# Deformable attention and binary convolution: tap-row sums joined in pairs before the output projection, and the opening order of projections, logits and positions rearranged

A Trainium2 kernel in raw Bass, reviewed for correctness before it was run.

## The reference

~~~python
import numpy as np
import jax
import jax.numpy as jnp
def _softmax(x, axis=-1):
    return jax.nn.softmax(x, axis=axis)
def _gelu(x):
    return jax.nn.gelu(x, approximate=True)
def _silu(x):
    return jax.nn.silu(x)
def _sigmoid(x):
    return jax.nn.sigmoid(x)
def _layernorm(x, axis=-1, eps=1e-05):
    m = jnp.mean(x, axis=axis, keepdims=True)
    v = jnp.var(x, axis=axis, keepdims=True)
    return (x - m) / jnp.sqrt(v + eps)
def _scatter_add(tgt, idx, src, axis=0):
    return tgt.at[idx].add(src)
def _segment_sum(src, seg, n):
    return jax.ops.segment_sum(src, seg, n)
kernel_name = 'mk_conv_seq_d2_conv_nchw256_r4_748b8f'
def setup_inputs(seed: int=0):
    np.random.seed(seed)
    _w = jnp.asarray
    def _rec_inputs():
        import jax
        import jax.numpy as jnp
        _gk = jax.random.key(seed)
        x = -0.0003929 + 0.9999 * jax.random.normal(jax.random.fold_in(_gk, 1), (4, 64, 32, 32), jnp.float32)
        return x
    x = _rec_inputs()
    def _L0_conv_setup():
        import jax, jax.numpy as jnp
        import numpy as np
        HEADS, LEVELS, POINTS = (8, 1, 4)
        key = jax.random.key(seed)
        ks = jax.random.split(key, 6)
        B, C, H, W = (4, 64, 32, 32)
        s = 0.02
        return {'x': jax.random.normal(ks[0], (B, C, H, W), jnp.float32), 'W_value': jax.random.normal(ks[1], (C, C), jnp.float32) * s, 'b_value': jnp.zeros((C,), jnp.float32), 'W_off': jax.random.normal(ks[2], (C, HEADS * LEVELS * POINTS * 2), jnp.float32) * s, 'b_off': jnp.zeros((HEADS * LEVELS * POINTS * 2,), jnp.float32), 'W_attn': jax.random.normal(ks[3], (C, HEADS * LEVELS * POINTS), jnp.float32) * s, 'b_attn': jnp.zeros((HEADS * LEVELS * POINTS,), jnp.float32), 'W_out': jax.random.normal(ks[4], (C, C), jnp.float32) * s, 'b_out': jnp.zeros((C,), jnp.float32)}
    _L0_conv_all = _L0_conv_setup()
    _L0_conv_in = {k: v for k, v in _L0_conv_all.items() if k in ('W_value', 'b_value', 'W_off', 'b_off', 'W_attn', 'b_attn', 'W_out', 'b_out')}
    del _L0_conv_all
    def _L1_conv_setup():
        import jax, jax.numpy as jnp
        import numpy as np
        from jax import lax
        N, C, H, W = (32, 64, 56, 56)
        K = 3
        BN_EPS = 1e-05
        def _binary_activation(x):
            sq = x * x
            o1 = jnp.where(x < -1.0, -1.0, sq + 2.0 * x)
            o2 = jnp.where(x < 0.0, o1, -sq + 2.0 * x)
            o3 = jnp.where(x < 1.0, o2, 1.0)
            return lax.stop_gradient(jnp.sign(x) - o3) + o3
        def _binarize_weights(w):
            scale = lax.stop_gradient(jnp.mean(jnp.abs(w), axis=(1, 2, 3), keepdims=True))
            cw = jnp.clip(w, -1.0, 1.0)
            return lax.stop_gradient(scale * jnp.sign(w) - cw) + cw
        key = jax.random.key(seed)
        ks = jax.random.split(key, 3)
        x = jax.random.normal(ks[0], (N, C, H, W), dtype=jnp.float32)
        conv_w = jax.random.uniform(ks[1], (C, C, K, K), dtype=jnp.float32) * 0.001
        return {'x': x, 'move0_bias': jnp.zeros((1, C, 1, 1), jnp.float32), 'conv_w': conv_w, 'bn_gamma': jnp.ones((C,), jnp.float32), 'bn_beta': jnp.zeros((C,), jnp.float32), 'move1_bias': jnp.zeros((1, C, 1, 1), jnp.float32), 'prelu_a': jnp.full((C,), 0.25, jnp.float32), 'move2_bias': jnp.zeros((1, C, 1, 1), jnp.float32)}
    _L1_conv_all = _L1_conv_setup()
    _L1_conv_in = {k: v for k, v in _L1_conv_all.items() if k in ('move0_bias', 'conv_w', 'bn_gamma', 'bn_beta', 'move1_bias', 'prelu_a', 'move2_bias')}
    del _L1_conv_all
    return {'x': x, 'L0_conv_W_value': _L0_conv_in['W_value'], 'L0_conv_b_value': _L0_conv_in['b_value'], 'L0_conv_W_off': _L0_conv_in['W_off'], 'L0_conv_b_off': _L0_conv_in['b_off'], 'L0_conv_W_attn': _L0_conv_in['W_attn'], 'L0_conv_b_attn': _L0_conv_in['b_attn'], 'L0_conv_W_out': _L0_conv_in['W_out'], 'L0_conv_b_out': _L0_conv_in['b_out'], 'L1_conv_move0_bias': _L1_conv_in['move0_bias'], 'L1_conv_conv_w': _L1_conv_in['conv_w'], 'L1_conv_bn_gamma': _L1_conv_in['bn_gamma'], 'L1_conv_bn_beta': _L1_conv_in['bn_beta'], 'L1_conv_move1_bias': _L1_conv_in['move1_bias'], 'L1_conv_prelu_a': _L1_conv_in['prelu_a'], 'L1_conv_move2_bias': _L1_conv_in['move2_bias']}
def reference(x, L0_conv_W_value, L0_conv_b_value, L0_conv_W_off, L0_conv_b_off, L0_conv_W_attn, L0_conv_b_attn, L0_conv_W_out, L0_conv_b_out, L1_conv_move0_bias, L1_conv_conv_w, L1_conv_bn_gamma, L1_conv_bn_beta, L1_conv_move1_bias, L1_conv_prelu_a, L1_conv_move2_bias):
    import jax
    import jax.numpy as jnp
    def _L0_conv_ref(x, W_value, b_value, W_off, b_off, W_attn, b_attn, W_out, b_out):
        import jax, jax.numpy as jnp
        import numpy as np
        HEADS, LEVELS, POINTS = (8, 1, 4)
        B, C, H, W = x.shape
        d = C // HEADS
        Nq = H * W
        q = x.reshape(B, C, Nq).transpose(0, 2, 1)
        v = (q @ W_value + b_value).reshape(B, Nq, HEADS, d)
        vflat = v.transpose(0, 2, 3, 1)
        off = (q @ W_off + b_off).reshape(B, Nq, HEADS, LEVELS, POINTS, 2)
        attn = jax.nn.softmax((q @ W_attn + b_attn).reshape(B, Nq, HEADS, LEVELS * POINTS), axis=-1)
        attn = attn.reshape(B, Nq, HEADS, POINTS)
        gy, gx = jnp.meshgrid(jnp.linspace(0.0, 1.0, H), jnp.linspace(0.0, 1.0, W), indexing='ij')
        ref = jnp.stack((gx, gy), axis=-1).reshape(1, Nq, 1, 1, 2)
        norm = jnp.array([W, H], jnp.float32)
        loc = ref + off[:, :, :, 0, :, :] / norm
        ix = loc[..., 0] * W - 0.5
        iy = loc[..., 1] * H - 0.5
        x0f, y0f = (jnp.floor(ix), jnp.floor(iy))
        wx1, wy1 = (ix - x0f, iy - y0f)
        x0, y0 = (x0f.astype(jnp.int32), y0f.astype(jnp.int32))
        def gather(xi, yi):
            valid = ((xi >= 0) & (xi < W) & (yi >= 0) & (yi < H)).astype(jnp.float32)
            idx = jnp.clip(yi, 0, H - 1) * W + jnp.clip(xi, 0, W - 1)
            idx = idx.transpose(0, 2, 1, 3).reshape(B, HEADS, 1, Nq * POINTS)
            g = jnp.take_along_axis(vflat, idx, axis=3)
            m = valid.transpose(0, 2, 1, 3).reshape(B, HEADS, 1, Nq * POINTS)
            return g * m
        def wshape(w):
            return w.transpose(0, 2, 1, 3).reshape(B, HEADS, 1, Nq * POINTS)
        sampled = gather(x0, y0) * wshape((1 - wx1) * (1 - wy1)) + gather(x0 + 1, y0) * wshape(wx1 * (1 - wy1)) + gather(x0, y0 + 1) * wshape((1 - wx1) * wy1) + gather(x0 + 1, y0 + 1) * wshape(wx1 * wy1)
        aw = attn.transpose(0, 2, 1, 3).reshape(B, HEADS, 1, Nq, POINTS)
        out = (sampled.reshape(B, HEADS, d, Nq, POINTS) * aw).sum(-1)
        out = out.transpose(0, 3, 1, 2).reshape(B, Nq, C)
        out = out @ W_out + b_out + q
        return out.transpose(0, 2, 1).reshape(B, C, H, W)
    def _L1_conv_ref(x, move0_bias, conv_w, bn_gamma, bn_beta, move1_bias, prelu_a, move2_bias):
        import jax, jax.numpy as jnp
        import numpy as np
        from jax import lax
        N, C, H, W = (32, 64, 56, 56)
        K = 3
        BN_EPS = 1e-05
        def _binary_activation(x):
            sq = x * x
            o1 = jnp.where(x < -1.0, -1.0, sq + 2.0 * x)
            o2 = jnp.where(x < 0.0, o1, -sq + 2.0 * x)
            o3 = jnp.where(x < 1.0, o2, 1.0)
            return lax.stop_gradient(jnp.sign(x) - o3) + o3
        def _binarize_weights(w):
            scale = lax.stop_gradient(jnp.mean(jnp.abs(w), axis=(1, 2, 3), keepdims=True))
            cw = jnp.clip(w, -1.0, 1.0)
            return lax.stop_gradient(scale * jnp.sign(w) - cw) + cw
        out = _binary_activation(x + move0_bias)
        bw = _binarize_weights(conv_w)
        y = lax.conv_general_dilated(out, bw, window_strides=(1, 1), padding=((1, 1), (1, 1)), dimension_numbers=('NCHW', 'OIHW', 'NCHW'))
        mean = jnp.mean(y, axis=(0, 2, 3), keepdims=True)
        var = jnp.var(y, axis=(0, 2, 3), keepdims=True)
        g = bn_gamma.reshape(1, -1, 1, 1)
        b = bn_beta.reshape(1, -1, 1, 1)
        y = (y - mean) * (g / jnp.sqrt(var + BN_EPS)) + b
        y = y + x
        y = y + move1_bias
        a = prelu_a.reshape(1, -1, 1, 1)
        y = jnp.where(y >= 0.0, y, a * y)
        return y + move2_bias
    def _gn(v, G=32, eps=1e-05):
        B_, C_, H_, W_ = v.shape
        g = v.reshape(B_, G, C_ // G, H_, W_)
        m = jnp.mean(g, axis=(2, 3, 4), keepdims=True)
        s = jnp.var(g, axis=(2, 3, 4), keepdims=True)
        return ((g - m) / jnp.sqrt(s + eps)).reshape(v.shape)
    def _ln_c(v, eps=1e-06):
        m = jnp.mean(v, axis=1, keepdims=True)
        s = jnp.var(v, axis=1, keepdims=True)
        return (v - m) / jnp.sqrt(s + eps)
    def _ln_t(v, eps=1e-05):
        m = jnp.mean(v, axis=-1, keepdims=True)
        s = jnp.var(v, axis=-1, keepdims=True)
        return (v - m) / jnp.sqrt(s + eps)
    def _to_tokens(v):
        B_, C_, H_, W_ = v.shape
        return v.reshape(B_, C_, H_ * W_).transpose(0, 2, 1)
    def _from_tokens(t, like):
        B_, C_, H_, W_ = like.shape
        return t.transpose(0, 2, 1).reshape(B_, C_, H_, W_)
    x = _L0_conv_ref(x, L0_conv_W_value, L0_conv_b_value, L0_conv_W_off, L0_conv_b_off, L0_conv_W_attn, L0_conv_b_attn, L0_conv_W_out, L0_conv_b_out)
    x = _L1_conv_ref(x, L1_conv_move0_bias, L1_conv_conv_w, L1_conv_bn_gamma, L1_conv_bn_beta, L1_conv_move1_bias, L1_conv_prelu_a, L1_conv_move2_bias)
    return x
_drawn_inputs = setup_inputs
def setup_inputs(seed=0):
    import zlib
    import numpy as np
    out = dict(_drawn_inputs(seed))
    spreads = {'L0_conv_b_value': (0.0, 0.1),
     'L0_conv_b_off': (0.0, 0.1),
     'L0_conv_b_attn': (0.0, 0.51),
     'L0_conv_b_out': (0.0, 0.1),
     'L1_conv_move0_bias': (0.0, 0.1),
     'L1_conv_bn_gamma': (1.0, 0.2),
     'L1_conv_bn_beta': (0.0, 0.1),
     'L1_conv_move1_bias': (0.0, 0.1),
     'L1_conv_prelu_a': (0.25, 0.2),
     'L1_conv_move2_bias': (0.0, 0.1)}
    factors = {'L0_conv_W_attn': 4.667, 'L1_conv_conv_w': 8.0}
    for name, (base, spread) in spreads.items():
        noise = np.random.default_rng([zlib.crc32(name.encode()), seed]).standard_normal(out[name].shape)
        drawn = base * np.exp(spread * noise) if base else spread * noise
        out[name] = jnp.asarray(drawn.astype(out[name].dtype))
    for name, factor in factors.items():
        out[name] = (out[name] * factor).astype(out[name].dtype)
    return out
~~~

## The kernel before

This version passed the check below.

~~~python
from contextlib import ExitStack
import numpy as np
import concourse.bass as bass
from concourse import mybir
F32 = mybir.dt.float32
BF16 = mybir.dt.bfloat16
I32 = mybir.dt.int32
ALU = mybir.AluOpType
ACT = mybir.ActivationFunctionType
AX = mybir.AxisListType
B, C, H, W = 4, 64, 32, 32
HEADS, POINTS = 8, 4
HD = C // HEADS
HP = HEADS * POINTS
NQ = H * W
PAIR = 2
G = B // PAIR
P = PAIR * C
YH = 2
RH = H // YH
HALF = RH * W
NCH = HALF // P
TAPS = 4
NT = TAPS * TAPS
TAP0 = -2
VP = W + TAPS
CP = W + 2
K = 3
BN_EPS = 1e-5
p_bv, p_bo, p_move0, p_gamma, p_beta, p_move1, p_prelu, p_move2 = range(8)
p_off = 8
p_att = p_off + 2
NPRM = p_att + HP
def constants():
    j = np.arange(W)
    second = (j >= W // 2).astype(np.float64)
    pos = np.linspace(0.0, 1.0, W) * W - 0.5 - j - second
    sel = np.zeros((P, P), np.float32)
    for g in range(G):
        for i in range(PAIR):
            for h in range(HEADS):
                row = g * C + i * HP + h * POINTS
                sel[row:row + POINTS, i * C + h * HD:i * C + (h + 1) * HD] = 1.0
    eye = np.eye(C)
    avg = np.block([[eye, eye], [eye, eye]]) * 0.5
    diff = np.block([[eye, -eye], [-eye, eye]]) * 0.5
    rows = [pos, j + second, -j, [-(TAP0 + k) for k in range(TAPS)], [0.5, -1.5]]
    rows = np.tile(np.concatenate(rows)[None], (P, 1))
    return np.concatenate([rows, sel, np.eye(P), avg, diff], 1).astype(np.float32)
c_pos, c_abs, c_neg = 0, W, 2 * W
c_tap = 3 * W
c_mid = c_tap + TAPS
c_sel = c_mid + 2
c_eye = c_sel + P
c_avg = c_eye + P
c_dif = c_avg + P
NCONST = c_dif + P
def deformable_attention_then_binary_conv(nc, x, const, w_in, w_out, params, w_conv, w_abs, out):
    ctx = ExitStack()
    with ctx:
        def sb(name, shape, dt=F32):
            return ctx.enter_context(nc.sbuf_tensor(name, shape, dt))
        def sem(name):
            return ctx.enter_context(nc.semaphore(name))
        xs = sb("xs", [P, G, NQ])
        cst = sb("cst", [P, NCONST])
        win = sb("win", [P, 3 * PAIR * HP + P])
        wp = win[:, 0:3 * PAIR * HP].rearrange("p (k n) -> p k n", k=3)
        wv = win[:, 3 * PAIR * HP:]
        wo = sb("wo", [P, P])
        ones = sb("ones", [P, P])
        prm = sb("prm", [P, NPRM])
        wcf = sb("wcf", [P, K * K * C])
        wab = sb("wab", [P, K * K * C])
        wcb = sb("wcb", [P, K * K, P], BF16)
        vpad = sb("vpad", [P, G, VP, VP])
        u = sb("u", [P, 2, YH, HALF])
        tab = sb("tab", [P, 3, HALF])
        hat = sb("hat", [P, 2, 2 * TAPS, HALF])
        ay = sb("ay", [P, 2, TAPS, HALF])
        lsub = sb("lsub", [P, YH, HALF])
        ex = sb("ex", [P, YH, HALF])
        prob = sb("prob", [P, YH, HALF])
        lmax = sb("lmax", [P, YH, HALF // POINTS])
        lsum = sb("lsum", [P, YH, HALF // POINTS])
        lrec = sb("lrec", [P, YH, HALF // POINTS])
        a = sb("a", [P, TAPS, HALF])
        PR = 8
        prod = sb("prod", [P, PR, G, HALF])
        sum2 = sb("sum2", [P, 2, 2, G, HALF])
        sum4 = sb("sum4", [P, 2, G, HALF])
        over = sb("over", [P, 2 * YH])
        overt = sb("overt", [P, 2, HALF])
        overs = sb("overs", [P, 2, HALF])
        flag = sb("flag", [1, 2])
        flagi = sb("flagi", [1, 1], I32)
        x1 = sb("x1", [P, G, NQ])
        sg = sb("sg", [P, G, CP, CP], BF16)
        wabs = sb("wabs", [P, K * K * C])
        bns = sb("bns", [P, G * YH, 6])
        mv = sb("mv", [P, 2])
        st = sb("st", [P, 16])
        spare = prod[:].rearrange("p r g n -> p (r g n)")
        def share(i, n, of=spare):
            return of[:, i * NQ:(i + n) * NQ]
        zz, zr, zq, res = (share(2 * i, 2).rearrange("p (g n) -> p g n", g=G) for i in range(4))
        gxy = share(0, 2).rearrange("p (d n) -> p d n", d=2)
        gt = share(2, 2).rearrange("p (d n) -> p d n", d=2)
        gatt, gay, ga = share(4, 1), share(5, 1), share(6, 1)
        gacc = share(0, 2, sum2[:].rearrange("p m j g n -> p (m j g n)")).rearrange("p (g n) -> p g n", g=G)
        bank = [ctx.enter_context(nc.psum_tensor(f"bank{i}", [P, HALF], F32)) for i in range(8)]
        ps_out = [[bank[0], bank[1]], [bank[2], bank[3]]]
        ps_w = [[bank[4], bank[5]], [bank[6], bank[7]]]
        ps_y = [[bank[4], bank[5]], [bank[6], bank[7]]]
        ps_v = [[bank[2], bank[1]], [bank[0], bank[3]]]
        ps_off = [[bank[4], bank[5]], [bank[0], bank[1]]]
        ps_log = [bank[6], bank[7]]
        ps_att = [bank[2], bank[3]]
        ps_flag = bank[2]
        s_x = [sem(f"x_in{yh}") for yh in range(YH)]
        s_cst = sem("const_in")
        s_win = sem("weights_in")
        s_prm = sem("params_in")
        s_late = sem("late_weights_in")
        s_zero = sem("memsets_done")
        s_off = sem("offsets_ready")
        s_log = sem("logits_ready")
        s_v = sem("values_ready")
        s_vp = sem("values_stored")
        s_u = sem("positions_ready")
        s_abs = sem("abs_ready")
        s_hat = sem("hats_ready")
        s_exp = sem("exp_ready")
        s_max = sem("max_ready")
        s_sub = sem("sub_ready")
        s_sum = sem("sums_ready")
        s_rec = sem("recips_ready")
        s_prob = sem("probs_ready")
        s_att = sem("probs_turned")
        s_ay = sem("ay_ready")
        s_a = sem("tap_weights_ready")
        s_ap = sem("last_tap_weights_ready")
        s_w = sem("spread_ready")
        s_p = sem("products_ready")
        s_s2 = sem("pair_sums_ready")
        s_s4 = sem("row_sums_ready")
        s_o = sem("projected")
        s_ov1 = sem("over_abs")
        s_ov = sem("over_ready")
        s_last = sem("last_pair_sums_ready")
        s_fps = sem("flag_summed")
        s_f1 = sem("flag_steps")
        s_flag = sem("flag_ready")
        s_x1 = sem("x1_ready")
        s_sg = sem("signs_ready")
        s_wc = sem("conv_weights_ready")
        s_wab = sem("abs_weights_ready")
        s_pre = sem("bn_constants")
        s_y = sem("conv_ready")
        s_bns = sem("bn_stats_done")
        s_mv = sem("bn_aggregated")
        s_pair = sem("bn_paired")
        s_st = sem("bn_steps")
        s_sd = sem("bn_root")
        s_k = sem("bn_scale_ready")
        s_z = sem("z_ready")
        s_r = sem("relu_ready")
        s_q = sem("line_ready")
        s_res = sem("result_ready")
        s_done = sem("stored")
        s_ga = sem("g_weights_ready")
        s_gw = sem("g_spread_ready")
        s_gt = sem("g_probs_turned")
        s_gd = sem("g_steps")
        s_gc = sem("g_accumulated")
        s_go = sem("g_projected")
        s_gx = sem("g_x1_ready")
        s_gs = sem("g_signs_ready")
        def chunk(t, g, yh):
            return t[:, g, yh * HALF:(yh + 1) * HALF]
        def rows(ap):
            return ap.rearrange("p (y x) -> p y x", x=W)
        def along(ap, d):
            n = ap.shape[1]
            return ap.unsqueeze(1).to_broadcast([P, RH, n]) if d == 0 else ap.unsqueeze(2).to_broadcast([P, n, W])
        def sel_of(g):
            return cst[g * C:(g + 1) * C, c_sel:c_sel + P]
        def v_window(g, yh, ky, kx):
            y0 = yh * RH + ky + yh
            r = vpad[:, g, y0:y0 + RH, kx:kx + W + 1]
            return bass.AP(r.tensor, r.offset, [r.ap[0], [VP, RH], [W // 2 + 1, 2], [1, W // 2]])
        def by_col_half(ap):
            return ap.rearrange("p (y a x) -> p y a x", a=2, x=W // 2)
        block = ctx.enter_context(nc.Block())
        @block.sync
        def _(sp):
            for yh in range(YH):
                for g in range(G):
                    src = x[PAIR * g:PAIR * (g + 1)].rearrange("b c h w -> (b c) (h w)")
                    sp.dma_start(chunk(xs, g, yh), src[:, yh * HALF:(yh + 1) * HALF]).then_inc(s_x[yh], 16)
                if yh == 0:
                    sp.dma_start(cst[:], const).then_inc(s_cst, 16)
            sp.dma_start(wo[:], w_out).then_inc(s_late, 16)
            sp.dma_start(wcf[:], w_conv).then_inc(s_late, 16)
            sp.dma_start(wab[:], w_abs).then_inc(s_late, 16)
            n = 0
            for yh in range(YH):
                for g in range(G):
                    n += 1
                    sp.wait_ge(s_res, n)
                    dst = out[PAIR * g:PAIR * (g + 1)].rearrange("b c h w -> (b c) (h w)")
                    sp.dma_start(dst[:, yh * HALF:(yh + 1) * HALF], chunk(res, g, yh)).then_inc(s_done, 16)
            sp.wait_ge(s_done, 16 * G * YH)
        @block.tensor
        def _(pe):
            def offsets(yh):
                for d in range(2):
                    for g in range(G):
                        mm = pe.matmul(ps_off[yh][d][g * C:(g + 1) * C, :], wp[:, d, :], chunk(xs, g, yh), start=True, stop=True)
                    mm.then_inc(s_off, 1)
            def logits_bias(yh):
                pe.matmul(ps_log[yh][:], ones[0:1, :], prm[0:1, p_att:p_att + HP].unsqueeze(1).to_broadcast([1, HALF // HP, HP]),
                          start=True, stop=False, skip_group_check=True)
            def logits(yh):
                for n in range(NCH):
                    for g in range(G):
                        at = n * P + g * C
                        q = yh * HALF + n * P
                        mm = pe.matmul(ps_log[yh][:, at:at + C], xs[:, g, q:q + P], wp[:, 2, :], start=False,
                                       stop=(n == NCH - 1 and g == G - 1), skip_group_check=True)
                mm.then_inc(s_log, 1)
            def values(yh):
                for g in range(G):
                    pe.matmul(ps_v[yh][g][:], wv, chunk(xs, g, yh), start=True, stop=True).then_inc(s_v, 1)
            def turn(yh):
                pe.wait_ge(s_prob, yh + 1)
                for n in range(NCH):
                    mm = pe.transpose(ps_att[yh][:, n * P:(n + 1) * P], prob[:, yh, n * P:(n + 1) * P], cst[:, c_eye:c_eye + P])
                mm.then_inc(s_att, 1)
            def spread(t):
                if t % TAPS == TAPS - 1:
                    pe.wait_ge(s_ap, t // TAPS + 1)
                else:
                    pe.wait_ge(s_a, t + 1 - t // TAPS)
                for g in range(G):
                    if t >= 2:
                        pe.wait_ge(s_p, 2 * (t - 2) + g + 1)
                    pe.matmul(ps_w[t % 2][g][:], sel_of(g), a[g * C:(g + 1) * C, t % TAPS, :], start=True, stop=True).then_inc(s_w, 1)
            def project(m):
                yh, ky = divmod(m, TAPS)
                pe.wait_ge(s_s4, m + 1)
                if m == 0:
                    pe.wait_ge(s_late, 48)
                    pe.wait_ge(s_u, 4)
                if m == TAPS:
                    pe.wait_ge(s_ay, 2 * TAPS)
                    pe.wait_ge(s_f1, 1)
                for g in range(G):
                    mm = pe.matmul(ps_out[yh][g][:], wo[:], sum4[:, m % 2, g, :], start=(ky == 0), stop=(ky == TAPS - 1))
                mm.then_inc(s_o, 1)
            def project_last(j):
                for g in range(G):
                    pe.wait_ge(s_last, G * j + g + 1)
                    mm = pe.matmul(ps_out[1][g][:], wo[:], sum2[:, 1, j, g, :], start=False, stop=(j == 1))
                    if j == 1:
                        mm.then_inc(s_o, 1)
            def convolve(yh, g, taps):
                for k in taps:
                    y0, x0 = yh * RH + k // K, k % K
                    mm = pe.matmul(ps_y[yh][g][:], wcb[:, k, :], sg[:, g, y0:y0 + RH, x0:x0 + W],
                                   start=(k == 0), stop=(k == K * K - 1))
                if taps[-1] == K * K - 1:
                    mm.then_inc(s_y, 1)
            def convolve_above():
                for g in range(G):
                    convolve(0, g, range(0, 2 * K))
            pe.wait_ge(s_zero, 1)
            for n in range(2):
                pe.matmul(bank[5][:], ones[:], ones[:].unsqueeze(1).to_broadcast([P, HALF // P, P]), start=True, stop=True)
            pe.wait_ge(s_prm, 16)
            logits_bias(0)
            pe.wait_ge(s_win, 16)
            pe.wait_ge(s_x[0], 32)
            logits(0)
            offsets(0)
            pe.wait_ge(s_x[1], 32)
            values(0)
            pe.wait_ge(s_cst, 16)
            pe.wait_ge(s_vp, 1)
            turn(0)
            values(1)
            logits_bias(1)
            logits(1)
            for t in range(NT * YH):
                if t == 0:
                    pe.wait_ge(s_u, 2)
                if t == 1:
                    pe.wait_ge(s_sub, 2)
                spread(t)
                if t == 1:
                    pe.wait_ge(s_vp, 4)
                    offsets(1)
                if t == 8:
                    turn(1)
                if t == 12:
                    pe.wait_ge(s_ov, 4)
                    pe.wait_ge(s_ay, TAPS)
                    pe.matmul(ps_flag[0:1, 0:4], ones[:, 0:1], over[:], start=True, stop=True).then_inc(s_fps, 1)
                if t % TAPS == TAPS - 1 and t > TAPS:
                    project(t // TAPS - 1)
            project_last(0)
            pe.wait_ge(s_wc, 2)
            pe.wait_ge(s_sg, 2)
            pe.wait_ge(s_p, 2 * (NT * YH - 1))
            convolve_above()
            project_last(1)
            pe.wait_ge(s_flag, 1)
            beyond = pe.value_load(flagi[0:1, 0:1], min_val=0, max_val=1)
            with pe.If(beyond > 0):
                pe.wait_ge(s_x1, 4)
                for n in range(2 * NCH):
                    mm = pe.transpose(bank[n // NCH][:, (n % NCH) * P:(n % NCH + 1) * P],
                                      prob[:, n // NCH, (n % NCH) * P:(n % NCH + 1) * P], cst[:, c_eye:c_eye + P])
                mm.then_inc(s_gt, 1)
                with pe.Fori(0, NQ) as key:
                    pe.wait_ge(s_ga, key + 1)
                    for g in range(G):
                        for yh in range(YH):
                            mm = pe.matmul(bank[4 + 2 * yh + g][:], sel_of(g), ga[g * C:(g + 1) * C, yh * HALF:(yh + 1) * HALF],
                                           start=True, stop=True)
                    mm.then_inc(s_gw, 1)
                pe.wait_ge(s_gc, 1)
                for yh in range(YH):
                    for g in range(G):
                        mm = pe.matmul(ps_out[yh][g][:], wo[:], chunk(gacc, g, yh), start=True, stop=True)
                mm.then_inc(s_go, 1)
                pe.wait_ge(s_gs, 4)
                convolve_above()
            pe.end_ifs()
            pe.wait_ge(s_p, 2 * NT * YH)
            for g in range(G):
                pe.wait_ge(s_sg, 3 + g)
                convolve(0, g, range(2 * K, K * K))
                convolve(1, g, range(K * K))
            pe.wait_ge(s_mv, 1)
            pe.matmul(bank[0][:, 0:2], cst[:, c_avg:c_avg + P], mv[:, 0:2], start=True, stop=True)
            pe.matmul(bank[0][:, 2:3], cst[:, c_dif:c_dif + P], mv[:, 0:1], start=True, stop=True,
                      skip_group_check=True).then_inc(s_pair, 1)
        @block.scalar
        def _(act):
            act.dma_start(prm[:], params).then_inc(s_prm, 16)
            act.dma_start(win[:], w_in).then_inc(s_win, 16)
            order = [(0, 0, 0), (0, 1, 0), (0, 0, 1), (0, 0, 2), (0, 0, 3), (0, 1, 1), (0, 1, 2), (0, 1, 3)]
            order += [(1, d, k) for d in range(2) for k in range(TAPS)]
            def distance(n):
                yh, d, k = order[n]
                act.wait_ge(s_u, 2 * yh + d + 1)
                if n >= 3:
                    act.wait_ge(s_hat, n - 2)
                nc.scalar.activation(tab[:, n % 3, :], u[:, d, yh, :], ACT.Abs, bias=cst[:, c_tap + k:c_tap + k + 1]).then_inc(s_abs, 1)
            def hats(first, last):
                distance(first)
                for n in range(first, last):
                    if n + 1 < last:
                        distance(n + 1)
                    yh, d, k = order[n]
                    act.wait_ge(s_abs, n + 1)
                    nc.scalar.activation(hat[:, yh, d * TAPS + k, :], tab[:, n % 3, :], ACT.Relu, bias=1.0, scale=-1.0).then_inc(s_hat, 1)
            act.wait_ge(s_sub, 1)
            nc.scalar.activation(ex[:, 0, :], lsub[:, 0, :], ACT.Exp).then_inc(s_exp, 1)
            act.wait_ge(s_cst, 16)
            hats(0, 2)
            act.wait_ge(s_prm, 16)
            act.wait_ge(s_zero, 2)
            for n in range(G * YH):
                yh, g = divmod(n, G)
                act.wait_ge(s_v, n + 1)
                y0 = yh * RH - TAP0
                nc.scalar.activation(vpad[:, g, y0:y0 + RH, -TAP0:W - TAP0], rows(ps_v[yh][g][:]), ACT.Identity,
                                     bias=prm[:, p_bv:p_bv + 1]).then_inc(s_vp, 1)
            hats(2, 8)
            act.wait_ge(s_sub, 2)
            nc.scalar.activation(ex[:, 1, :], lsub[:, 1, :], ACT.Exp).then_inc(s_exp, 1)
            hats(8, 16)
            for n in range(2 * YH):
                yh, d = divmod(n, 2)
                if n >= 2:
                    act.wait_ge(s_ov, n - 1)
                nc.scalar.activation(overt[:, n % 2, :], u[:, d, yh, :], ACT.Abs, bias=cst[:, c_mid:c_mid + 1]).then_inc(s_ov1, 1)
                act.wait_ge(s_ov1, n + 1)
                nc.scalar.activation(overs[:, n % 2, :], overt[:, n % 2, :], ACT.Relu, bias=cst[:, c_mid + 1:c_mid + 2],
                                     accum_out=over[:, n:n + 1]).then_inc(s_ov, 1)
            act.wait_ge(s_late, 48)
            act.wait_ge(s_zero, 3)
            for i in range(PAIR):
                at = slice(i * C, (i + 1) * C)
                nc.scalar.activation(wcb[at, :, at], wcf[at, :].rearrange("p (k c) -> p k c", k=K * K), ACT.Sign).then_inc(s_wc, 1)
            nc.scalar.activation(wabs[:], wab[:], ACT.Abs, accum_out=st[:, 0:1]).then_inc(s_wab, 1)
            act.wait_ge(s_zero, 4)
            act.wait_ge(s_wab, 1)
            def signs(wait_on, done):
                for n in range(G * YH):
                    yh, g = divmod(n, G)
                    act.wait_ge(wait_on, n + 1)
                    nc.scalar.activation(sg[:, g, 1 + yh * RH:1 + (yh + 1) * RH, 1:1 + W], rows(chunk(x1, g, yh)), ACT.Sign,
                                         bias=prm[:, p_move0:p_move0 + 1]).then_inc(done, 1)
            signs(s_x1, s_sg)
            act.wait_ge(s_flag, 1)
            beyond = act.value_load(flagi[0:1, 0:1], min_val=0, max_val=1)
            with act.If(beyond > 0):
                signs(s_gx, s_gs)
            act.end_ifs()
            nc.scalar.activation(st[:, 14:15], ones[:, 0:1], ACT.Sqrt)
            act.wait_ge(s_st, 3)
            nc.scalar.activation(st[:, 8:9], st[:, 7:8], ACT.Sqrt).then_inc(s_sd, 1)
            act.wait_ge(s_k, 3)
            for n in range(G * YH):
                yh, g = divmod(n, G)
                act.wait_ge(s_z, n + 1)
                nc.scalar.activation(chunk(zr, g, yh), chunk(zz, g, yh), ACT.Relu, bias=st[:, 12:13]).then_inc(s_r, 1)
                nc.scalar.activation(chunk(zq, g, yh), chunk(zz, g, yh), ACT.Identity, bias=st[:, 13:14],
                                     scale=prm[:, p_prelu:p_prelu + 1]).then_inc(s_q, 1)
        @block.gpsimd
        def _(pool):
            pool.memset(ones[:], 1.0).then_inc(s_zero, 1)
            pool.memset(vpad[:].rearrange("p g y x -> p (g y x)"), 0.0).then_inc(s_zero, 1)
            pool.memset(wcb[:].rearrange("p k c -> p (k c)"), 0.0).then_inc(s_zero, 1)
            pool.memset(sg[:].rearrange("p g y x -> p (g y x)"), 0.0).then_inc(s_zero, 1)
            def last_weight(m):
                yh, ky = divmod(m, TAPS)
                pool.wait_ge(s_ay, m + 1)
                pool.wait_ge(s_hat, 5 if yh == 0 else 12)
                if m >= 1:
                    pool.wait_ge(s_w, 2 * TAPS * m)
                pool.tensor_tensor(a[:, TAPS - 1, :], ay[:, yh, ky, :], hat[:, yh, TAPS - 1, :], ALU.mult).then_inc(s_ap, 1)
            last_weight(0)
            for m in range(TAPS * YH - 1):
                for j in range(2):
                    t = TAPS * m + 2 * j
                    pool.wait_ge(s_p, 2 * (t + 2))
                    if m >= 2:
                        pool.wait_ge(s_s4, m - 1)
                    pool.tensor_tensor(sum2[:, m % 2, j], prod[:, t % PR], prod[:, (t + 1) % PR], ALU.add).then_inc(s_s2, 1)
                last_weight(m + 1)
                pool.wait_ge(s_s2, 2 * m + 2)
                if m >= 2:
                    pool.wait_ge(s_o, m - 1)
                pool.tensor_tensor(sum4[:, m % 2], sum2[:, m % 2, 0], sum2[:, m % 2, 1], ALU.add).then_inc(s_s4, 1)
        @block.vector
        def _(dve):
            def positions(yh):
                for d in range(2):
                    n = 2 * yh + d
                    dve.wait_ge(s_off, n + 1)
                    at = cst[:, c_pos:c_pos + W] if d == 0 else cst[:, c_pos + yh * RH:c_pos + (yh + 1) * RH]
                    nc.vector.scalar_tensor_tensor(out=rows(u[:, d, yh, :]), in0=rows(ps_off[yh][d][:]), scalar=prm[:, p_off + d:p_off + d + 1],
                                                   in1=along(at, d), op0=ALU.add, op1=ALU.add).then_inc(s_u, 1)
            def grouped(ap):
                return ap.rearrange("p (n k) -> p n k", k=POINTS)
            def spread_points(ap):
                return ap.unsqueeze(2).to_broadcast([P, HALF // POINTS, POINTS])
            def softmax_head(yh):
                dve.wait_ge(s_log, yh + 1)
                nc.vector.tensor_reduce(lmax[:, yh, :], grouped(ps_log[yh][:]), AX.X, ALU.max).then_inc(s_max, 1)
                dve.wait_ge(s_max, yh + 1)
                nc.vector.tensor_tensor(grouped(lsub[:, yh, :]), grouped(ps_log[yh][:]), spread_points(lmax[:, yh, :]),
                                        ALU.subtract).then_inc(s_sub, 1)
            def softmax_sum(yh):
                dve.wait_ge(s_exp, yh + 1)
                nc.vector.tensor_reduce(lsum[:, yh, :], grouped(ex[:, yh, :]), AX.X, ALU.add).then_inc(s_sum, 1)
            def softmax_recip(yh):
                dve.wait_ge(s_sum, yh + 1)
                nc.vector.reciprocal(lrec[:, yh, :], lsum[:, yh, :]).then_inc(s_rec, 1)
            def softmax_scale(yh):
                dve.wait_ge(s_rec, yh + 1)
                nc.vector.tensor_tensor(grouped(prob[:, yh, :]), grouped(ex[:, yh, :]), spread_points(lrec[:, yh, :]),
                                        ALU.mult).then_inc(s_prob, 1)
            def attend(yh, ky):
                dve.wait_ge(s_att, yh + 1)
                dve.wait_ge(s_hat, (2 if ky == 0 else 5 + ky) if yh == 0 else 13 + ky)
                nc.vector.tensor_tensor(ay[:, yh, ky, :], ps_att[yh][:], hat[:, yh, TAPS + ky, :], ALU.mult).then_inc(s_ay, 1)
            def weight(t):
                if t % TAPS == TAPS - 1:
                    return
                yh, k = divmod(t, NT)
                ky, kx = divmod(k, TAPS)
                dve.wait_ge(s_ay, yh * TAPS + ky + 1)
                dve.wait_ge(s_hat, (1 if kx == 0 else 2 + kx) if yh == 0 else 9 + kx)
                if t >= TAPS:
                    dve.wait_ge(s_w, 2 * (t - TAPS + 1))
                nc.vector.tensor_tensor(a[:, t % TAPS, :], ay[:, yh, ky, :], hat[:, yh, kx, :], ALU.mult).then_inc(s_a, 1)
            def product(t):
                yh, k = divmod(t, NT)
                ky, kx = divmod(k, TAPS)
                if t == 0:
                    dve.wait_ge(s_vp, 4)
                if t >= PR:
                    dve.wait_ge(s_s2, (t - PR) // 2 + 1)
                for g in range(G):
                    dve.wait_ge(s_w, 2 * t + g + 1)
                    nc.vector.tensor_tensor(by_col_half(prod[:, t % PR, g, :]), by_col_half(ps_w[t % 2][g][:]),
                                            v_window(g, yh, ky, kx), ALU.mult).then_inc(s_p, 1)
            def residual_of(yh, g, done):
                nc.vector.scalar_tensor_tensor(out=chunk(x1, g, yh), in0=ps_out[yh][g][:], scalar=prm[:, p_bo:p_bo + 1],
                                               in1=chunk(xs, g, yh), op0=ALU.add, op1=ALU.add).then_inc(done, 1)
            def residual(yh, done):
                for g in range(G):
                    residual_of(yh, g, done)
            def last_pair(j):
                m = TAPS * YH - 1
                dve.wait_ge(s_s4, m - 1)
                for g in range(G):
                    t = TAPS * m + 2 * j
                    dve.wait_ge(s_p, 2 * (t + 1) + g + 1)
                    nc.vector.tensor_tensor(sum2[:, 1, j, g, :], prod[:, t % PR, g, :], prod[:, (t + 1) % PR, g, :],
                                            ALU.add).then_inc(s_last, 1)
            softmax_head(0)
            dve.wait_ge(s_cst, 16)
            dve.wait_ge(s_prm, 16)
            positions(0)
            softmax_sum(0)
            softmax_recip(0)
            softmax_scale(0)
            attend(0, 0)
            weight(0)
            weight(1)
            softmax_head(1)
            attends = {1: (0, 1), 5: (0, 2), 9: (0, 3), 13: (1, 0), 16: (1, 1), 18: (1, 2), 20: (1, 3)}
            for t in range(NT * YH):
                if t in attends:
                    attend(*attends[t])
                if t == 2:
                    positions(1)
                if t == 4:
                    softmax_sum(1)
                if t == 6:
                    softmax_recip(1)
                if t == 7:
                    softmax_scale(1)
                if t == 14:
                    dve.wait_ge(s_fps, 1)
                    nc.vector.reduce_sum(flag[:, 0:1], ps_flag[0:1, 0:4], AX.X).then_inc(s_f1, 1)
                if t == 16:
                    dve.wait_ge(s_f1, 1)
                    nc.vector.tensor_scalar(flagi[:], flag[:, 0:1], 0.0, None, ALU.is_gt).then_inc(s_flag, 1)
                if t == 18:
                    dve.wait_ge(s_wab, 1)
                    nc.vector.tensor_scalar(st[:, 1:2], st[:, 0:1], 1.0 / (K * K * C), None, ALU.mult).then_inc(s_pre, 1)
                    nc.vector.tensor_tensor(st[:, 4:5], prm[:, p_beta:p_beta + 1], prm[:, p_move1:p_move1 + 1], ALU.add).then_inc(s_pre, 1)
                    nc.vector.tensor_scalar(st[:, 5:6], prm[:, p_prelu:p_prelu + 1], -1.0, 1.0, ALU.mult, ALU.add).then_inc(s_pre, 1)
                    dve.wait_ge(s_pre, 3)
                    nc.vector.tensor_tensor(st[:, 2:3], st[:, 1:2], st[:, 1:2], ALU.mult).then_inc(s_pre, 1)
                    nc.vector.tensor_tensor(st[:, 3:4], st[:, 1:2], prm[:, p_gamma:p_gamma + 1], ALU.mult).then_inc(s_pre, 1)
                if t + 2 < NT * YH:
                    weight(t + 2)
                product(t)
                if t == NT + 8:
                    dve.wait_ge(s_o, TAPS)
                    residual(0, s_x1)
                if t == NT * YH - 2:
                    last_pair(0)
            last_pair(1)
            for g in range(G):
                dve.wait_ge(s_o, TAPS * YH - 1 + g + 1)
                residual_of(1, g, s_x1)
            beyond = dve.value_load(flagi[0:1, 0:1], min_val=0, max_val=1)
            with dve.If(beyond > 0):
                dve.wait_ge(s_gt, 1)
                for yh in range(YH):
                    nc.vector.tensor_copy(gatt[:, yh * HALF:(yh + 1) * HALF], bank[yh][:]).then_inc(s_gd, 1)
                    for d in range(2):
                        at = cst[:, c_abs:c_abs + W] if d == 0 else cst[:, c_abs + yh * RH:c_abs + (yh + 1) * RH]
                        nc.vector.tensor_tensor(rows(gxy[:, d, yh * HALF:(yh + 1) * HALF]), rows(u[:, d, yh, :]), along(at, d),
                                                ALU.add).then_inc(s_gd, 1)
                nc.vector.memset(gacc[:].rearrange("p g n -> p (g n)"), 0.0).then_inc(s_gd, 1)
                def general_hat(axis, key, times, into, base, done):
                    dve.wait_ge(s_gd, base)
                    nc.vector.tensor_scalar(gt[:, 0, :], gxy[:, axis, :], cst[:, bass.ds(c_neg + key, 1)], 1.0, ALU.add,
                                            ALU.add).then_inc(s_gd, 1)
                    dve.wait_ge(s_gd, base + 1)
                    nc.vector.tensor_scalar(gt[:, 1, :], gt[:, 0, :], -1.0, 2.0, ALU.mult, ALU.add).then_inc(s_gd, 1)
                    dve.wait_ge(s_gd, base + 2)
                    nc.vector.tensor_tensor(gt[:, 0, :], gt[:, 0, :], gt[:, 1, :], ALU.min).then_inc(s_gd, 1)
                    dve.wait_ge(s_gd, base + 3)
                    nc.vector.scalar_tensor_tensor(out=into, in0=gt[:, 0, :], scalar=0.0, in1=times, op0=ALU.max,
                                                   op1=ALU.mult).then_inc(done, 1)
                SETUP, PER_Y, PER_X = 7, 4, 3 + G * YH
                with dve.Fori(0, H) as key_y:
                    at_y = SETUP + key_y * (PER_Y + PER_X * W)
                    general_hat(1, key_y, gatt, gay, at_y, s_gd)
                    with dve.Fori(0, W) as key_x:
                        at_x = at_y + PER_Y + PER_X * key_x
                        general_hat(0, key_x, gay, ga, at_x, s_ga)
                        dve.wait_ge(s_gw, W * key_y + key_x + 1)
                        for g in range(G):
                            value = vpad[:, g].rearrange("p y x -> p (y x)")[
                                :, bass.ds(key_y * VP + key_x + (VP + 1) * -TAP0, 1)]
                            for yh in range(YH):
                                nc.vector.scalar_tensor_tensor(out=chunk(gacc, g, yh), in0=bank[4 + 2 * yh + g][:], scalar=value,
                                                               in1=chunk(gacc, g, yh), op0=ALU.mult, op1=ALU.add).then_inc(s_gd, 1)
                dve.wait_ge(s_gd, SETUP + H * (PER_Y + PER_X * W))
                dve.sem_inc(s_gc, 1)
                dve.wait_ge(s_go, 1)
                dve.wait_ge(s_sg, 4)
                for yh in range(YH):
                    residual(yh, s_gx)
            dve.end_ifs()
            for n in range(G * YH):
                g, yh = divmod(n, YH)
                dve.wait_ge(s_y, n + 1)
                nc.vector.bn_stats(bns[:, n, :], ps_y[yh][g][:]).then_inc(s_bns, 1)
            dve.wait_ge(s_bns, G * YH)
            nc.vector.bn_aggr(mv[:], bns[:].rearrange("p n s -> p (n s)")).then_inc(s_mv, 1)
            dve.wait_ge(s_pair, 1)
            nc.vector.tensor_copy(st[:, 9:12], bank[0][:, 0:3]).then_inc(s_st, 1)
            dve.wait_ge(s_st, 1)
            dve.wait_ge(s_pre, 5)
            nc.vector.scalar_tensor_tensor(out=st[:, 6:7], in0=st[:, 11:12], scalar=st[:, 11:12], in1=st[:, 10:11], op0=ALU.mult,
                                           op1=ALU.add).then_inc(s_st, 1)
            dve.wait_ge(s_st, 2)
            nc.vector.tensor_scalar(st[:, 7:8], st[:, 6:7], st[:, 2:3], BN_EPS, ALU.mult, ALU.add).then_inc(s_st, 1)
            dve.wait_ge(s_sd, 1)
            nc.vector.reciprocal(st[:, 6:7], st[:, 8:9]).then_inc(s_st, 1)
            dve.wait_ge(s_st, 4)
            nc.vector.scalar_tensor_tensor(out=st[:, 8:9], in0=st[:, 6:7], scalar=st[:, 6:7], in1=st[:, 7:8], op0=ALU.mult,
                                           op1=ALU.mult).then_inc(s_st, 1)
            dve.wait_ge(s_st, 5)
            nc.vector.tensor_scalar(st[:, 11:12], st[:, 8:9], -0.5, 1.5, ALU.mult, ALU.add).then_inc(s_st, 1)
            dve.wait_ge(s_st, 6)
            nc.vector.scalar_tensor_tensor(out=st[:, 10:11], in0=st[:, 11:12], scalar=st[:, 6:7], in1=st[:, 3:4], op0=ALU.mult,
                                           op1=ALU.mult).then_inc(s_k, 1)
            dve.wait_ge(s_k, 1)
            nc.vector.scalar_tensor_tensor(out=st[:, 12:13], in0=st[:, 9:10], scalar=st[:, 10:11], in1=st[:, 4:5], op0=ALU.mult,
                                           op1=ALU.subtract, reverse1=True).then_inc(s_k, 1)
            dve.wait_ge(s_k, 2)
            nc.vector.tensor_scalar(st[:, 13:14], st[:, 12:13], prm[:, p_prelu:p_prelu + 1], prm[:, p_move2:p_move2 + 1], ALU.mult, ALU.add).then_inc(s_k, 1)
            def scaled(n):
                yh, g = divmod(n, G)
                nc.vector.scalar_tensor_tensor(out=chunk(zz, g, yh), in0=ps_y[yh][g][:], scalar=st[:, 10:11], in1=chunk(x1, g, yh),
                                               op0=ALU.mult, op1=ALU.add).then_inc(s_z, 1)
            def prelu(n):
                yh, g = divmod(n, G)
                dve.wait_ge(s_r, n + 1)
                dve.wait_ge(s_q, n + 1)
                nc.vector.scalar_tensor_tensor(out=chunk(res, g, yh), in0=chunk(zr, g, yh), scalar=st[:, 5:6], in1=chunk(zq, g, yh),
                                               op0=ALU.mult, op1=ALU.add).then_inc(s_res, 1)
            for n in range(G * YH):
                scaled(n)
                if n >= 2:
                    prelu(n - 2)
            prelu(2)
            prelu(3)
def kernel(**inputs):
    import concourse.bacc as _bacc
    from concourse.bass_utils import run_bass_kernel_spmd as _run
    def get(name):
        return np.ascontiguousarray(inputs[name])
    def blocks(w):
        out = np.zeros((P, w.shape[1] * PAIR), w.dtype)
        for i in range(PAIR):
            out[i * w.shape[0]:(i + 1) * w.shape[0], i * w.shape[1]:(i + 1) * w.shape[1]] = w
        return out
    w_off = get("L0_conv_W_off").reshape(C, HP, 2)
    w_proj = np.stack([blocks(w_off[:, :, 0]), blocks(w_off[:, :, 1]), blocks(get("L0_conv_W_attn"))], 1)
    conv_w = get("L1_conv_conv_w")
    params = [get(n).reshape(C) for n in ("L0_conv_b_value", "L0_conv_b_out", "L1_conv_move0_bias", "L1_conv_bn_gamma",
                                          "L1_conv_bn_beta", "L1_conv_move1_bias", "L1_conv_prelu_a", "L1_conv_move2_bias")]
    arrays = {
        "x": get("x"),
        "const": constants(),
        "w_in": np.concatenate([w_proj.reshape(P, -1), blocks(get("L0_conv_W_value"))], 1),
        "w_out": blocks(get("L0_conv_W_out")),
        "params": np.concatenate([np.tile(np.stack(params, 1), (PAIR, 1)), np.tile(get("L0_conv_b_off").reshape(HP, 2), (B, 1)),
                                  np.tile(get("L0_conv_b_attn").reshape(1, HP), (P, 1))], 1),
        "w_conv": np.tile(conv_w.transpose(1, 2, 3, 0).reshape(C, K * K * C), (PAIR, 1)),
        "w_abs": np.tile(conv_w.reshape(C, C * K * K), (PAIR, 1)),
    }
    arrays = {n + "_dram": np.ascontiguousarray(v) for n, v in arrays.items()}
    nc = _bacc.Bacc("TRN2", target_bir_lowering=False, num_devices=1)
    args = [nc.dram_tensor(n, v.shape, F32, kind="ExternalInput").ap() for n, v in arrays.items()]
    args.append(nc.dram_tensor("out_dram", (B, C, H, W), F32, kind="ExternalOutput").ap())
    deformable_attention_then_binary_conv(nc, *args)
    r = _run(nc, [arrays], core_ids=[0])
    return r.results[0]["out_dram"]
~~~

## The change

The change halves the output-projection work for the first six tap rows. The Vector engine adds two row sums of `sum4` into a new buffer `sum8`, and TensorE projects each pair with one matmul per image pair. Row 6 and the last row keep their own projections. The opening is also reordered: the second half's logits come before its values, and the y positions come after the first softmax, so that exp and the turned probabilities are ready sooner.

~~~diff
--- before.py
+++ after.py
@@ -88,8 +88,9 @@
         PR = 8
         prod = sb("prod", [P, PR, G, HALF])
         sum2 = sb("sum2", [P, 2, 2, G, HALF])
         sum4 = sb("sum4", [P, 2, G, HALF])
+        sum8 = sb("sum8", [P, G, HALF])
         over = sb("over", [P, 2 * YH])
         overt = sb("overt", [P, 2, HALF])
         overs = sb("overs", [P, 2, HALF])
         flag = sb("flag", [1, 2])
@@ -143,8 +144,9 @@
         s_w = sem("spread_ready")
         s_p = sem("products_ready")
         s_s2 = sem("pair_sums_ready")
         s_s4 = sem("row_sums_ready")
+        s_s8 = sem("two_rows_sums_ready")
         s_o = sem("projected")
         s_ov1 = sem("over_abs")
         s_ov = sem("over_ready")
         s_last = sem("last_pair_sums_ready")
@@ -245,19 +247,24 @@
                 for g in range(G):
                     if t >= 2:
                         pe.wait_ge(s_p, 2 * (t - 2) + g + 1)
                     pe.matmul(ps_w[t % 2][g][:], sel_of(g), a[g * C:(g + 1) * C, t % TAPS, :], start=True, stop=True).then_inc(s_w, 1)
-            def project(m):
-                yh, ky = divmod(m, TAPS)
-                pe.wait_ge(s_s4, m + 1)
-                if m == 0:
+            def project_two_rows(j):
+                yh = j // 2
+                pe.wait_ge(s_s8, j + 1)
+                if j == 0:
                     pe.wait_ge(s_late, 48)
                     pe.wait_ge(s_u, 4)
-                if m == TAPS:
+                if j == 2:
                     pe.wait_ge(s_ay, 2 * TAPS)
                     pe.wait_ge(s_f1, 1)
                 for g in range(G):
-                    mm = pe.matmul(ps_out[yh][g][:], wo[:], sum4[:, m % 2, g, :], start=(ky == 0), stop=(ky == TAPS - 1))
+                    mm = pe.matmul(ps_out[yh][g][:], wo[:], sum8[:, g, :], start=(j != 1), stop=(j == 1))
+                mm.then_inc(s_o, 1)
+            def project_row_6():
+                pe.wait_ge(s_s4, 7)
+                for g in range(G):
+                    mm = pe.matmul(ps_out[1][g][:], wo[:], sum4[:, 0, g, :], start=False, stop=False)
                 mm.then_inc(s_o, 1)
             def project_last(j):
                 for g in range(G):
                     pe.wait_ge(s_last, G * j + g + 1)
@@ -284,14 +291,14 @@
             logits(0)
             offsets(0)
             pe.wait_ge(s_x[1], 32)
             values(0)
+            logits_bias(1)
             pe.wait_ge(s_cst, 16)
             pe.wait_ge(s_vp, 1)
             turn(0)
+            logits(1)
             values(1)
-            logits_bias(1)
-            logits(1)
             for t in range(NT * YH):
                 if t == 0:
                     pe.wait_ge(s_u, 2)
                 if t == 1:
@@ -305,10 +312,11 @@
                 if t == 12:
                     pe.wait_ge(s_ov, 4)
                     pe.wait_ge(s_ay, TAPS)
                     pe.matmul(ps_flag[0:1, 0:4], ones[:, 0:1], over[:], start=True, stop=True).then_inc(s_fps, 1)
-                if t % TAPS == TAPS - 1 and t > TAPS:
-                    project(t // TAPS - 1)
+                if t in (13, 21, 29):
+                    project_two_rows((t - 13) // 8)
+            project_row_6()
             project_last(0)
             pe.wait_ge(s_wc, 2)
             pe.wait_ge(s_sg, 2)
             pe.wait_ge(s_p, 2 * (NT * YH - 1))
@@ -443,19 +451,18 @@
                     pool.tensor_tensor(sum2[:, m % 2, j], prod[:, t % PR], prod[:, (t + 1) % PR], ALU.add).then_inc(s_s2, 1)
                 last_weight(m + 1)
                 pool.wait_ge(s_s2, 2 * m + 2)
                 if m >= 2:
-                    pool.wait_ge(s_o, m - 1)
+                    pool.wait_ge(s_s8, m // 2)
                 pool.tensor_tensor(sum4[:, m % 2], sum2[:, m % 2, 0], sum2[:, m % 2, 1], ALU.add).then_inc(s_s4, 1)
         @block.vector
         def _(dve):
-            def positions(yh):
-                for d in range(2):
-                    n = 2 * yh + d
-                    dve.wait_ge(s_off, n + 1)
-                    at = cst[:, c_pos:c_pos + W] if d == 0 else cst[:, c_pos + yh * RH:c_pos + (yh + 1) * RH]
-                    nc.vector.scalar_tensor_tensor(out=rows(u[:, d, yh, :]), in0=rows(ps_off[yh][d][:]), scalar=prm[:, p_off + d:p_off + d + 1],
-                                                   in1=along(at, d), op0=ALU.add, op1=ALU.add).then_inc(s_u, 1)
+            def positions(yh, d):
+                dve.wait_ge(s_off, 2 * yh + d + 1)
+                at = cst[:, c_pos:c_pos + W] if d == 0 else cst[:, c_pos + yh * RH:c_pos + (yh + 1) * RH]
+                nc.vector.scalar_tensor_tensor(out=rows(u[:, d, yh, :]), in0=rows(ps_off[yh][d][:]),
+                                               scalar=prm[:, p_off + d:p_off + d + 1], in1=along(at, d), op0=ALU.add,
+                                               op1=ALU.add).then_inc(s_u, 1)
             def grouped(ap):
                 return ap.rearrange("p (n k) -> p n k", k=POINTS)
             def spread_points(ap):
                 return ap.unsqueeze(2).to_broadcast([P, HALF // POINTS, POINTS])
@@ -505,8 +512,13 @@
                                                in1=chunk(xs, g, yh), op0=ALU.add, op1=ALU.add).then_inc(done, 1)
             def residual(yh, done):
                 for g in range(G):
                     residual_of(yh, g, done)
+            def two_rows(j):
+                dve.wait_ge(s_s4, 2 * j + 2)
+                if j:
+                    dve.wait_ge(s_o, j)
+                nc.vector.tensor_tensor(sum8[:], sum4[:, 0], sum4[:, 1], ALU.add).then_inc(s_s8, 1)
             def last_pair(j):
                 m = TAPS * YH - 1
                 dve.wait_ge(s_s4, m - 1)
                 for g in range(G):
@@ -516,12 +528,13 @@
                                             ALU.add).then_inc(s_last, 1)
             softmax_head(0)
             dve.wait_ge(s_cst, 16)
             dve.wait_ge(s_prm, 16)
-            positions(0)
+            positions(0, 0)
             softmax_sum(0)
             softmax_recip(0)
             softmax_scale(0)
+            positions(0, 1)
             attend(0, 0)
             weight(0)
             weight(1)
             softmax_head(1)
@@ -529,9 +542,10 @@
             for t in range(NT * YH):
                 if t in attends:
                     attend(*attends[t])
                 if t == 2:
-                    positions(1)
+                    positions(1, 0)
+                    positions(1, 1)
                 if t == 4:
                     softmax_sum(1)
                 if t == 6:
                     softmax_recip(1)
@@ -554,15 +568,17 @@
                 if t + 2 < NT * YH:
                     weight(t + 2)
                 product(t)
                 if t == NT + 8:
-                    dve.wait_ge(s_o, TAPS)
+                    dve.wait_ge(s_o, 2)
                     residual(0, s_x1)
+                if t in (12, 20, 28):
+                    two_rows((t - 12) // 8)
                 if t == NT * YH - 2:
                     last_pair(0)
             last_pair(1)
             for g in range(G):
-                dve.wait_ge(s_o, TAPS * YH - 1 + g + 1)
+                dve.wait_ge(s_o, 5 + g)
                 residual_of(1, g, s_x1)
             beyond = dve.value_load(flagi[0:1, 0:1], min_val=0, max_val=1)
             with dve.If(beyond > 0):
                 dve.wait_ge(s_gt, 1)
~~~

## The check

The check is the build for the chip, then a run in the instruction-level simulator with its race detector on. The run must end, and the outputs must be finite and agree with the reference within bounds. The ways it can end:

A. it passes
B. a data race: two accesses to the same memory (SBUF, PSUM or DRAM) that nothing orders, a PSUM bank conflict among them
C. a semaphore race: a wait that different increments can meet, or an increment or clear that is not ordered with a wait and can change what the wait sees
D. deadlock or hang: instructions wait on each other for ever, whether the build finds the cycle, the simulator stops, or the run times out
E. NaN or inf turns up in an output or on the way
F. wrong values: finite, but they differ from the reference by more than the check allows
G. a read of memory that was never written or still holds another tile's data, or an access out of bounds
H. the build refuses the kernel: no space, an operand or instruction that the hardware rules do not allow, or a check of the builder such as low-precision accumulation
I. the chip stops the program with an error

## The review, before the run

**sum4, Pool to Vector.** Pool writes slot `m % 2`. `two_rows(j)` waits `s_s4 >= 2*j + 2`, so rows 2j and 2j+1 have both landed.
- For reuse, Pool waits `s_s8 >= m // 2`: 1 for m=2 and 3, 2 for m=4 and 5, 3 for m=6. Each value covers the pair that read the slot.
- Row 6 lands in slot 0. It is read by `project_row_6` after `s_s4 >= 7`, and nothing writes the slot later.

**sum8, Vector to TensorE.** `project_two_rows(j)` waits `s_s8 >= j + 1`. The next write waits `s_o >= j`, which is the previous projection's increment. One buffer is enough.

**s_o counts.** The pairs give 1, 2, 3, row 6 gives 4, and `project_last(1)` gives 5 and 6. `residual(0)` waits 2, which is both pairs of half 0. The final residuals wait `5 + g`. All match. The last wait also carries Pool's `sum4(6)` reads of `sum2` to Vector through TensorE's `s_s4 >= 7`. Later overwrites of `sum2` by `gacc` and of `prod` by `zz` therefore stay ordered.

**Accumulation flags.** `start=(j != 1)` opens half 0 at j=0 and half 1 at j=2. `stop=(j == 1)` closes half 0. Row 6 uses neither flag, and `project_last(1)` closes half 1.
- Banks 0 and 1 are first written by a projection after `s_u >= 4`, so the second offsets have been read.
- Banks 2 and 3 are first written by a projection after `s_ay >= 8` and `s_f1 >= 1`, so the turned probabilities and the flag have been read.

**Deadlock.** The new Vector waits sit inside the tap loop and deserve the least trust.
- At t=12, `s_s4 >= 2` needs products through 7, `attend(0, 2)` (issued at t=5) and spreads through 7. All come earlier.
- At t=20, `s_s4 >= 4` needs products through 15, spreads through 15, `s_s8 >= 1` and `attend(1, 0)` (issued at t=13). `s_o >= 1` needs TensorE's work after spread 13.
- At t=28, `s_s4 >= 6` needs products and spreads through 23, `attend(1, 2)` (issued at t=18) and `s_s8 >= 2`. `s_o >= 2` follows spread 21.
- TensorE waits for each pair after spreads 13, 21 and 29. Vector's additions follow products 12, 20 and 28, so they never need a later spread.
- Pool issues `last_weight(m + 1)` before the `s_s8` wait of `sum4(m)`. Spreads 15, 23 and 31 are therefore not held behind it.
- The `prod` ring agrees. Product 20 needs `s_s2 >= 7`, which lies behind `sum4(2)` and `s_s8 >= 1` from t=12. Product 28 needs 11, behind `sum4(4)` and `s_s8 >= 2` from t=20.

**Opening order.**
- `logits_bias(1)` opens bank 7, which has no earlier user, and reads `ones` and `prm`, both already awaited. The transposes in between go to bank 2.
- `values(1)` uses banks 0 and 3. `s_vp >= 4` still precedes offsets(1) and the second turn.
- `positions(0, 1)` now follows the softmax. ScalarE issues `ex[:, 0]` before `hats(0, 2)`, which needs `s_u >= 2`, so exp is not blocked by the move. `turn(0)` needs `s_vp >= 1` and `s_prob >= 1`, and neither needs Vector's `attend(0, 0)`.
- `s_u` still increments in the order (0,0), (0,1), (1,0), (1,1). Bank 5 is reused only after `s_u >= 2`.

**Space and shapes.** `sum8` adds 4096 bytes per partition. The total is about 202,400 bytes, against roughly 208 KiB usable by the Trainium skill's page "SBUF — State Buffer". Its shape `[P, G, HALF]` matches both inputs, and each matmul still has 512 fp32 columns in one bank. One more semaphore is within the 256 on the core, of which some are reserved.

**Numerics.** Only the fp32 addition order changes. A sign could flip where `x1 + move0` is within rounding of zero, but with 262,144 elements and differences near 1e-7 that is unlikely to matter. All of `sum8` is written before it is read.

Chances: A 93%, B 2%, C 1%, D 2%, E 0.3%, F 1%, G 0.2%, H 0.4%, I 0.1%.

Forecast: A

## The result

The version passed the check.

## Why

The check passed, so no wait went unmet and no race was reported in that run. The code accounts for this as follows. Every altered variant named below is worked out from the lines and was not run.

**Pool's guard on `sum4`.** The reader of rows 0 to 5 is now Vector, and the guard moved with it: `pool.wait_ge(s_s8, m // 2)`. It asks for 1 at m=2 and 3, 2 at m=4 and 5, and 3 at m=6. Each value means that the addition which read that slot has finished. Keeping the old `pool.wait_ge(s_o, m - 1)` would have asked for 2 at m=3. The second projection needs the second addition, and that addition needs `sum4(3)`, so Pool, Vector and TensorE would have waited for ever.

**The single `sum8` buffer.** `pe.wait_ge(s_s8, j + 1)` orders the read after the write, and `dve.wait_ge(s_o, j)` orders the next write after the read. In the present placement the second wait is not the sole order. `product(20)` has already waited on `s_w` for spread 20, which TensorE issues after the first projection, and `product(28)` likewise follows the second. The Trainium skill's page "TensorE: Matmul & The Clock Gate" says that matmuls complete in program order. The explicit wait keeps the order if the additions are moved.

**Placement in the tap loops.** Vector adds after `product(t)` at t=12, 20 and 28, and TensorE waits after spreads 13, 21 and 29. Product 12 needs no spread later than 12, and spread 12 stands before TensorE's wait. If TensorE's first wait stood after spread 11, spread 12 would sit behind it in code order. Vector would then wait in product 12 for spread 12, while TensorE waited for the addition placed after product 12.

On Vector's side the margin is one trip: an addition moved behind product 14 would need a spread that stands behind TensorE's wait. The Pool inputs are early enough. `s_s4` at 2, 4 and 6 needs products and spreads only through 7, 15 and 23.

**Renumbered `s_o`.** The increments are three pairs, row 6, then one for each image pair: 1 to 6. `dve.wait_ge(s_o, 2)` covers half 0, and `dve.wait_ge(s_o, 5 + g)` covers half 1. Leaving `TAPS * YH - 1 + g + 1` would have asked for 8 and 9, which never come. Asking for 4 would have let the residual read a bank before its last projection.

**Accumulation.** `start=(j != 1)` opens half 0 at j=0 and half 1 at j=2. With `start=True` on j=1, rows 0 and 1 of half 0 would have been overwritten. Row 6 and the last row pass `start=False` and keep adding.

**The opening.** `turn(0)` waits for `s_vp`. ScalarE reaches that store only after `hats(0, 2)`, which needs `s_u >= 2` and therefore `positions(0, 1)`. Vector issues it before `attend(0, 0)`, which waits for `turn(0)` and, through `s_hat >= 2`, for the second of those hats. With those two calls exchanged, `attend(0, 0)` would hold back the positions that `turn(0)` depends on, and the kernel would hang.

**What is not settled.** The result does not show whether the `beyond > 0` branch ran. It gives no error figures, so how many signs, if any, flipped under the new addition order is unknown. No timing is shown, so the gain is not established.

## On a chip

The simulator pass says nothing about speed on a chip: the new `sum8` addition has two SBUF inputs, and the Trainium skill's "SBUF — State Buffer" page says that such a Vector instruction contends with a GpSimd instruction that reads SBUF, which Pool's sums do. The semaphore orderings traced in the code do not depend on how long an instruction takes, but no chip run is shown.

## The review in hindsight

The review forecast A and the result agrees. The deciding step was its deadlock count. It named the Vector waits inside the tap loop as the place that deserved the least trust, then gave the highest product, spread and attend that each one needs: 7, 15 and 23 for the three `s_s4` waits. It also checked the opposite direction, that Vector's additions "never need a later spread".

The second strong step was following every consumer of the renumbered `s_o`, including its indirect use: the last waits also show that Pool has finished reading `sum2` and `prod` before those buffers are used again.

The point on `turn(0)` is correct but compressed. It does not write out the path from `s_vp` through `hats(0, 2)` and `s_u` to `positions(0, 1)`, which is one reason why the place of that call before `attend(0, 0)` is essential; the `s_hat` wait in `attend(0, 0)` is another. Its estimate that sign flips were unlikely to matter fits the pass, though no error figure confirms it.

## What to carry to other kernels

When a new stage is put between a producer and a consumer, list every wait on the old consumer's semaphore: the buffer guard has to follow the new reader, and every threshold on a semaphore with fewer increments has to be counted again. For two unrolled loops on in-order engines, write down for each new wait the highest trip it needs from the other engine, and check that this trip stands earlier in the code there. When fewer matmuls feed an accumulation, check again which one opens each group, because a matmul that starts a group overwrites what is there.
